# A change to a kernel

A Trainium2 kernel in raw Bass. Each change is traced through the code before it is run; then its result is given, and at the end why.

## The inputs

From the reference program:

~~~python
kernel_name = 'mk_seq_postln_d1_jaxref_r4_d4c86f'
_drawn_inputs = setup_inputs
def setup_inputs(seed: int=0):
    np.random.seed(seed)
    _w = jnp.asarray
    def _L0_attn_setup():
        import jax, jax.numpy as jnp
        import numpy as np
        B, T, D = (2, 512, 1024)
        H = 32
        HKV = 1
        HD = D // H
        key = jax.random.key(seed)
        ks = jax.random.split(key, 9)
        s = lambda fan_in: 1.0 / np.sqrt(fan_in)
        return {'x': jax.random.normal(ks[0], (B, T, D), dtype=jnp.float32), 'wq_w': jax.random.normal(ks[1], (H * HD, D), dtype=jnp.float32) * s(D), 'wq_b': jax.random.normal(ks[2], (H * HD,), dtype=jnp.float32) * 0.02, 'wk_w': jax.random.normal(ks[3], (HKV * HD, D), dtype=jnp.float32) * s(D), 'wk_b': jax.random.normal(ks[4], (HKV * HD,), dtype=jnp.float32) * 0.02, 'wv_w': jax.random.normal(ks[5], (HKV * HD, D), dtype=jnp.float32) * s(D), 'wv_b': jax.random.normal(ks[6], (HKV * HD,), dtype=jnp.float32) * 0.02, 'wo_w': jax.random.normal(ks[7], (D, H * HD), dtype=jnp.float32) * s(H * HD), 'wo_b': jax.random.normal(ks[8], (D,), dtype=jnp.float32) * 0.02}
    _L0_attn_in = _L0_attn_setup()
    def _L0_ffn_setup():
        import jax, jax.numpy as jnp
        import numpy as np
        FP8_MAX = 448.0
        EPS = 1e-12
        key = jax.random.key(seed)
        kx, kw = jax.random.split(key)
        x = jax.random.normal(kx, (8, 512, 1024), dtype=jnp.float32)
        weight = jax.random.normal(kw, (1024, 1024), dtype=jnp.float32) * 0.02
        return {'x': x, 'weight': weight}
    _L0_ffn_in = _L0_ffn_setup()
    _d = {'L0_attn_x': _L0_attn_in['x'], 'L0_attn_wq_w': _L0_attn_in['wq_w'], 'L0_attn_wq_b': _L0_attn_in['wq_b'], 'L0_attn_wk_w': _L0_attn_in['wk_w'], 'L0_attn_wk_b': _L0_attn_in['wk_b'], 'L0_attn_wv_w': _L0_attn_in['wv_w'], 'L0_attn_wv_b': _L0_attn_in['wv_b'], 'L0_attn_wo_w': _L0_attn_in['wo_w'], 'L0_attn_wo_b': _L0_attn_in['wo_b'], 'L0_ffn_weight': _L0_ffn_in['weight']}
    _x0 = _d['L0_attn_x']
    _d['L0_attn_x'] = jax.random.normal(jax.random.fold_in(jax.random.key(seed), 1), (2, 2048, 1024), dtype=_x0.dtype)
    del _x0
    return _d
def setup_inputs(seed=0):
    import zlib
    import numpy as np
    out = dict(_drawn_inputs(seed))
    spreads = {}
    factors = {'L0_attn_wq_b': 31.818, 'L0_attn_wk_b': 64.0, 'L0_attn_wo_b': 3.015}
    for name, (base, spread) in spreads.items():
        noise = np.random.default_rng([zlib.crc32(name.encode()), seed]).standard_normal(out[name].shape)
        drawn = base * np.exp(spread * noise) if base else spread * noise
        out[name] = jnp.asarray(drawn.astype(out[name].dtype))
    for name, factor in factors.items():
        out[name] = (out[name] * factor).astype(out[name].dtype)
    return out
~~~

## The kernel

This version passes the check below. Parts that the changes do not touch are left out, as marked.

~~~python
from contextlib import ExitStack
import concourse.bass as bass
from concourse import mybir
F32 = mybir.dt.float32
F32R = mybir.dt.float32r
BF16 = mybir.dt.bfloat16
I32 = mybir.dt.int32
ALU = mybir.AluOpType
ACT = mybir.ActivationFunctionType
AX = mybir.AxisListType
RMAX = bass.bass_isa.ReduceOp.max
P = 128
FP8_MAX = 448.0
# ... lines 14 to 17 left out
def build(nc, x_t, x, w_qkv, b_qkv, w_o, b_o, w_f, out, B, T, H):
    D = x.shape[1]
    HD = D // H
    KT = D // P
    NB = 512
    TB = B * T // NB
    JB = T // NB
    QT = NB // P
    TT = T // P
    TILES = B * TT
    HG = P // HD
    G = H // HG
    MT = G + 1
    NH = D // 512
    SR = 3 * HD
    SM = SR + 2
    SCALE = float(HD) ** -0.5
    SAFE_NORMS = (EXP_SAFE / SCALE) ** 2
    SLOTS = QT
    REPS = HD // HG
    FIXED = 4 + HG
    LN = 7
    LN2 = 6
    assert KT == B * G // 2
# ... lines 42 to 49 stand in the diff
    x_tiles = x.rearrange("(n p) d -> n p d", p=P)
    out_tiles = out.rearrange("(n p) d -> n p d", p=P)
    ctx = ExitStack()
    def sem(name):
        return ctx.enter_context(nc.semaphore(name))
    with ctx:
# ... lines 56 to 68 stand in the diff
            xt_raw = sb("xt_raw", [P, KT, NB], F32, s)
            xt_hi = sb("xt_hi", [P, 2, KT, NB], F32R, s)
            xt_lo0 = sb("xt_lo0", [P, KT, NB], F32R, s)
            with ExitStack() as s_stage:
                w_stage = sb("w_stage", [P, 2, KT, P], F32, s_stage)
# ... lines 74 to 91 stand in the diff
        with ExitStack() as s:
            wo_hi = sb("wo_hi", [P, KT, D], F32R, s)
# ... lines 94 to 125 stand in the diff
            wf_lo = sb("wf_lo", [P, KT, D], F32R, s)
            s.enter_context(nc.sbuf_tensor("res_place", [P, D], F32))
            wf = sb("wf", [P, KT, D], F32, s)
            x1 = sb("x1", [P, 4, D], F32, s)
            x_sim = sb("x_sim", [P, 2, D], F32, s)
            xs_hi = sb("xs_hi", [P, 2, KT, P], F32R, s)
            xs_lo = sb("xs_lo", [P, 2, KT, P], F32R, s)
            y2 = sb("y2", [P, 2, D], F32, s)
            stats2 = sb("stats2", [P, 2, NH, 6], F32, s)
            moments2 = sb("moments2", [P, 2, 4], F32, s)
        bank = ctx.enter_context(nc.psum_tensor("bank", [P, 8, 512], F32))
        Y_BANK, DEN_BANK, KV_BANK = 7, 6, 6
# ... lines 138 to 147 left out
        qkv_done = sem("qkv_done")
# ... lines 149 to 151 left out
        norm_read = sem("norm_read")
        hi_cut = sem("hi_cut")
        lo_cut = sem("lo_cut")
# ... lines 155 to 161 stand in the diff
        k_sq = sem("k_sq")
# ... lines 163 to 174 stand in the diff
        m_turned = sem("m_turned")
        m_hi_cut, m_lo_cut = sem("m_hi_cut"), sem("m_lo_cut")
        m_sent = sem("m_sent")
        attend_go = sem("attend_go")
        wo_in = [sem(f"wo_in{i}") for i in range(4)]
# ... lines 180 to 186 stand in the diff
        masked = sem("masked")
        pv_done = sem("pv_done")
        acc_done = sem("acc_done")
        den_done = sem("den_done")
        den_read = sem("den_read")
        spread_done = sem("spread_done")
# ... lines 193 to 199 left out
        end_in = [sem(f"end_in{t}") for t in range(QT)]
        res_ready = sem("res_ready")
        ln1 = sem("ln1")
        x1_sent = sem("x1_sent")
        end_sent = sem("end_sent")
        piece_in = sem("piece_in")
        piece_clip = sem("piece_clip")
        piece_sent = sem("piece_sent")
# ... lines 208 to 221 left out
        SEQ_GROUPS = JB * G
        def key_tiles(j):
            return QT * (j + 1)
        def group(b, j, gp, r):
            return b * SEQ_GROUPS + (j * G + r) + gp * 2
# ... lines 227 to 229 left out
        def projected(b, j, gp):
            return b * TT + (j - 1) * QT + gp
        def stored_alone(b, j, gp):
            return b * (TT - QT) + (j - 1) * QT + gp
        def first_query(j, t):
            return P * max(0, t - QT * j)
        def pairs_of_groups(eng, b, body):
            for j in range(JB):
                first, last = int(j == 0), int(j == JB - 1)
# ... lines 239 to 250 left out
        def wait_apart(eng, semaphore, value):
            eng.wait_ge(semaphore, value)
            eng.sem_inc(passed, 1)
        def one(ap):
            return ap.rearrange("p a n -> p (a n)")
# ... lines 256 to 259 left out
        def _(sp):
# ... lines 261 to 270 left out
            for m in range(1, MT):
                load_w(m)
            sp.dma_start(wf_tile[:], w_f[:, 0]).then_inc(wf_tile_in, 16)
            with sp.Fori(1, TB) as tb:
                for half in range(2):
                    k = slice(half * KT // 2, (half + 1) * KT // 2)
                    sp.wait_ge(xt_cut, tb * 2 + (half + 1))
                    sp.dma_start(xt_raw[:, k], x_t[bass.ds(tb, 1), :, k].rearrange("a p k n -> p (a k) n")).then_inc(xt_in, 16)
                    wait_apart(sp, xt_in, tb * 32 + 16 * (half + 1))
                sp.wait_ge(wf_tile_read, tb + 1)
                sp.dma_start(wf_tile[:], one(w_f[:, bass.ds(tb, 1)])).then_inc(wf_tile_in, 16)
# ... lines 282 to 290 stand in the diff
            sp.sem_inc(project_over, 1)
            needed = sp.value_load(flag[0:1, 0:1], min_val=0, max_val=1)
# ... lines 293 to 302 stand in the diff
                            head = bass.ds(hp * 2 + r, 1)
                            sp.wait_ge(m_turned, n + 1)
                            for rows, src in ((0, q_hi_m), (HD, q_lo_m), (2 * HD, q_hi_m)):
                                sp.dma_start(q_m[rows:rows + HD, r].bitcast(F32).rearrange("p (t n) -> p t n", n=NB),
# ... lines 307 to 345 stand in the diff
                pairs_of_groups(sp, b, body)
                for t in range(QT):
                    tile = projected(b, JB, t)
                    if t == 0:
# ... lines 350 to 356 stand in the diff
            sp.wait_ge(x1_sent, 16 * (TILES - B * QT + 1))
            for r in range(4):
                sp.dma_start(x1[:, r], x1_d[r]).then_inc(x1_in[r], 16)
            sp.wait_ge(end_sent, 16 * QT * (B + 1))
            with sp.Fori(1, TILES // 4) as i:
                for r in range(4):
                    sp.wait_ge(f_read, i * 4 + r + 1)
                    sp.dma_start(x1[:, r], x1_d[bass.ds(i * 4 + r, 1)].rearrange("a p d -> p (a d)")).then_inc(x1_in[r], 16)
# ... lines 365 to 367 left out
        def _(pool):
            pool.sem_inc(xt_cut, 2)
            nc.gpsimd.memset(ident[:], 0.0).then_inc(consts, 1)
            nc.gpsimd.memset(mask_bf[:], 0.0).then_inc(consts, 1)
# ... lines 372 to 375 left out
            nc.gpsimd.affine_select(out=ident[:], in_=ident[:], compare_op=ALU.not_equal, fill=1.0,
                                    base=0, pattern=[[-1, P]], channel_multiplier=1).then_inc(consts, 1)
            nc.gpsimd.affine_select(out=mask_bf[:], in_=mask_bf[:], compare_op=ALU.is_ge, fill=MASKED,
                                    base=0, pattern=[[-1, P]], channel_multiplier=1).then_inc(consts, 1)
            for h in range(HG):
                pool.wait_ge(consts, 7 + h)
# ... lines 382 to 387 stand in the diff
                wait_apart(pool, done, before + (NH + 2))
                nc.gpsimd.tensor_tensor(moments[:, 2:3], moments[:, 1:2], exponent[:], ALU.pow).then_inc(done, 1)
            def cut_x(i, r):
                tb = i * 2 + r
                wait_apart(pool, qkv_done, tb * MT + MT)
                if r == 1:
                    pool.wait_ge(w_cut, MT)
                for half in range(2):
                    k = slice(half * KT // 2, (half + 1) * KT // 2)
# ... lines 397 to 400 left out
                    nc.gpsimd.tensor_tensor(xt_lo[r][:, k], xt_raw[:, k], xt_hi[:, r, k].bitcast(F32), ALU.subtract).then_inc(xt_cut, 1)
            cut_x(0, 1)
            with pool.Fori(1, TB // 2) as i:
                for r in range(2):
                    cut_x(i, r)
# ... lines 406 to 428 stand in the diff
                    if j > 0:
                        tile = projected(b, j, gp)
                        wait_apart(pool, att_hi_cut, tile + 1)
                        heads = att[:, (j - 1) % 2 * G:(j - 1) % 2 * G + G, bass.ds(gp * P, P)]
                        nc.gpsimd.tensor_tensor(att_lo[:], heads, att_hi[:].bitcast(F32), ALU.subtract).then_inc(att_cut, 1)
                    for r in range(2):
                        n, s0 = group(b, j, gp, r), step(b, j, gp, r)
                        for i in range(QT):
                            t = QT * j + i
                            off = first_query(j, t)
                            wait_apart(pool, p_done, s0 * 2 + (2 * t + 4))
                            tri = prob[:, t % SLOTS, :, off:off + P]
                            nc.gpsimd.affine_select(out=tri, in_=tri, compare_op=ALU.is_ge, fill=0.0, base=0,
                                                    pattern=[[0, HG], [1, P]], channel_multiplier=-1).then_inc(masked, 1)
                        if j > 0 and r == 0:
                            pool.wait_ge(res_in, stored_alone(b, j, gp) * 16 + 16)
                            nc.gpsimd.tensor_tensor(res[:], res[:], bo[:], ALU.add).then_inc(res_ready, 1)
# ... lines 446 to 448 left out
                for t in range(QT):
                    tile = projected(b, JB, t)
                    pool.wait_ge(att_hi_cut, tile + 1)
                    heads = att[:, (JB - 1) % 2 * G:(JB - 1) % 2 * G + G, t * P:(t + 1) * P]
# ... lines 453 to 480 left out
        def _(act):
# ... lines 482 to 499 left out
            def send(tb, m):
                act.wait_ge(lo_cut, tb * G + (m + 3))
                rows = slice(m * P, (m + 1) * P)
                act.dma_start(q_hi_d[bass.ds(tb, 1), rows].rearrange("a p n -> p (a n)"), part_hi[:, m % 2].bitcast(F32)).then_inc(part_sent[m % 2], 16)
                act.dma_start(q_lo_d[bass.ds(tb, 1), rows].rearrange("a p n -> p (a n)"), part_lo[:, m % 2].bitcast(F32)).then_inc(part_sent[m % 2], 16)
            def add_bias(tb, m, at):
                act.wait_ge(qkv_done, tb * MT + (at + 1 + 2 * MT))
                if m == G:
                    nc.scalar.activation(one(kv[:, bass.ds(tb, 1)]), bank[:, KV_BANK], ACT.Identity, bias=bias[:, m:m + 1]).then_inc(raw_ready, 1)
                else:
                    u = tb * G + m
                    act.wait_ge(lo_cut, u + 1)
                    nc.scalar.activation(raw[:, m % 2], bank[:, m % 2], ACT.Identity, bias=bias[:, m:m + 1]).then_inc(raw_ready, 1)
                    act.wait_ge(norm_done, u + 1)
                    nc.scalar.activation(sq[:, m % 2], bank[:, m % 2], ACT.Square, bias=bias[:, m:m + 1]).then_inc(sq_ready, 1)
            with act.Fori(0, TB - 1) as tb:
                for m in range(MT):
                    add_bias(tb, m, m)
                    if m >= 1:
                        send(tb, m - 1)
            def square_keys(tb):
                act.wait_ge(centred, tb // JB + 1)
# ... lines 522 to 532 stand in the diff
                if m >= 1:
                    send(TB - 1, m - 1)
# ... lines 535 to 547 stand in the diff
            act.wait_ge(qkv_done, (TB + 2) * MT)
            act.dma_start(bo[:], b_o).then_inc(bo_in, 16)
            for k in range(4):
                upper_wo(k)
            for k in range(4, KT):
                act.wait_ge(wo_cut, k - 3)
# ... lines 554 to 558 left out
            with act.If(needed == 1):
                act.sem_inc(m_sent, 32 * JB)
                with act.Fori(0, B) as b:
                    with act.Fori(0, H) as h:
                        act.wait_ge(m_lo_cut, b * H + h + 2)
# ... lines 564 to 567 left out
            with act.Fori(0, B) as b:
                act.wait_ge(end_sent, b * (16 * QT) + 16 * QT)
                act.wait_ge(ln1, b * (TT * LN) + LN)
                def body(j, gp, first, last):
                    for r in range(2):
                        s0 = step(b, j, gp, r)
                        for t in range(key_tiles(j)):
                            off = first_query(j, t)
                            act.wait_ge(pv_done, s0 + (t + 1))
                            act.wait_ge(acc_done, s0 + (t + 1))
                            for p in range(2):
                                act.wait_ge(s_done, s0 * 2 + (2 * t + p + 2))
                                nc.scalar.activation(prob[:, t % SLOTS, 2 * p:2 * p + 2, off:NB], bank[:, 2 * p:2 * p + 2, off:NB],
                                                     ACT.Exp, scale=SCALE).then_inc(p_done, 1)
                            if t == 1 and not (first and r == 0):
                                act.wait_ge(pv_done, s0 + SLOTS)
                                nc.scalar.activation(group_before(j, gp, r), bank[:, 4 + (1 - r)], ACT.Copy).then_inc(pv_moved, 1)
                            if j > 0 and r == 0 and t == key_tiles(j) // 2 - 1:
# ... lines 586 to 591 stand in the diff
                nc.scalar.activation(att[:, (JB - 1) % 2 * G + G - 1], bank[:, 5], ACT.Copy).then_inc(pv_moved, 1)
                def end_store(t):
                    tile = projected(b, JB, t)
                    act.wait_ge(ln1, tile * LN + (LN + 6))
                    act.dma_start(x1_d[bass.ds(tile, 1)].rearrange("a p d -> p (a d)"), end_res[:, t]).then_inc(end_sent, 16)
                for t in range(QT):
                    act.wait_ge(att_ready, b * SEQ_GROUPS + (SEQ_GROUPS + 2))
                    act.wait_ge(y_done, projected(b, JB, t) * 2 + 2)
                    heads = att[:, (JB - 1) % 2 * G:(JB - 1) % 2 * G + G, t * P:(t + 1) * P]
                    nc.scalar.activation(end_hi[:, t % 2], heads, ACT.Copy).then_inc(att_hi_cut, 1)
# ... lines 602 to 628 left out
        def _(dve):
# ... lines 630 to 661 left out
            def cut_queries(tb, m, at):
# ... lines 663 to 670 left out
                if m == 1:
                    dve.wait_ge(wf_tile_in, tb * 16 + 16)
                    nc.vector.tensor_reduce(amax_w[:, bass.ds(tb, 1)], wf_tile[:], AX.X, ALU.max, apply_absolute_value=True).then_inc(wf_tile_read, 1)
            def sum_keys(tb, at):
                dve.wait_ge(raw_ready, tb * MT + (at + 3))
                nc.vector.reduce_sum(centre_part[0:SR, bass.ds(tb, 1)], one(kv[0:SR, bass.ds(tb, 1)]), AX.X).then_inc(k_summed, 1)
# ... lines 677 to 681 left out
            def centre_keys(b):
                keys = kv[0:SR, b * JB:(b + 1) * JB]
                dve.wait_ge(k_summed, TB + 2 * b)
                nc.vector.reduce_sum(centre[0:SR, b:b + 1], centre_part[0:SR, b * JB:(b + 1) * JB], AX.X).then_inc(k_summed, 1)
                dve.wait_ge(k_summed, TB + 2 * b + 1)
                nc.vector.tensor_scalar(centre[0:SR, b:b + 1], centre[0:SR, b:b + 1], 1.0 / T, None, ALU.mult).then_inc(k_summed, 1)
                dve.wait_ge(k_summed, TB + 2 * b + 2)
# ... lines 689 to 696 stand in the diff
            sum_keys(TB - 1, 0)
            for m in range(G):
                cut_queries(TB - 1, m, m + 1)
                if m < 2:
                    centre_keys(m)
                if m == 2:
                    dve.wait_ge(v_turned, 1)
                    nc.vector.tensor_copy(v_t[:].rearrange("p t q d -> p (t q d)"), bank[:, 4:6].rearrange("p a n -> p (a n)")).then_inc(v_copied, 1)
# ... lines 705 to 712 left out
            nc.vector.memset(small[:, 0:3], 0.0).then_inc(bound_steps, 1)
# ... lines 714 to 763 left out
            with dve.Fori(0, B) as b:
                def body(j, gp, first, last):
                    for r in range(2):
# ... lines 767 to 769 left out
                        for t in range(NT):
                            off = first_query(j, t)
                            if t >= 1:
                                dve.wait_ge(p_done, s0 * 2 + (2 * t + 4))
                                if t >= QT * j:
                                    dve.wait_ge(masked, n * QT + (t - QT * j + 1))
                                new = prob[:, t % SLOTS, :, off:NB]
                                if t == 1:
                                    if off > 0:
                                        nc.vector.tensor_copy(acc[:, r, :, 0:off], prob[:, 0, :, 0:off])
                                    nc.vector.tensor_tensor(acc[:, r, :, off:NB], prob[:, 0, :, off:NB], new, ALU.add).then_inc(acc_done, 2)
                                else:
                                    dve.wait_ge(acc_done, s0 + (t + SLOTS))
                                    nc.vector.tensor_tensor(acc[:, r, :, off:NB], acc[:, r, :, off:NB], new, ALU.add).then_inc(acc_done, 1)
                            if t == 2 and not (first and r == 0):
                                invert(n - 1)
                            if t == 3 and not (first and r == 0):
                                normalise_group(n - 1, group_before(j, gp, r))
# ... lines 788 to 796 stand in the diff
                                    add_residual(res[:], tile, 0, Y_BANK)
                                if r == 1 and t == min(NT // 2 + 4, NT - 1):
                                    add_residual(res[:], tile, 1, Y_BANK)
                                    dve.wait_ge(y_read, tile * 2 + 4)
                                    moments_of(res[:], stats[:, 0], moments[:, 0], ln1, tile * LN + LN)
                                if r == 1 and t == NT - 1:
                                    normalise(res[:], moments[:, 0], ln1, tile * LN + LN)
                                    largest(res[:], tile)
                pairs_of_groups(dve, b, body)
                invert(b * SEQ_GROUPS + (SEQ_GROUPS - 1))
                normalise_group(b * SEQ_GROUPS + (SEQ_GROUPS - 1), att[:, (JB - 1) % 2 * G + G - 1])
# ... lines 808 to 871 left out
        def _(pe):
# ... lines 873 to 886 left out
            def project(tb, r, m):
# ... lines 888 to 892 left out
                dst = bank[:, m % 2 if m < G else KV_BANK]
                for k in range(KT):
                    if k % (KT // 2) == 0:
                        pe.wait_ge(xt_cut, tb * 2 + (2 + k // (KT // 2) + 1))
                    for a, c in THREE:
                        last = nc.tensor.matmul(dst, (w_hi, w_lo)[a][:, m, k], (xt_hi[:, r], xt_lo[r])[c][:, k],
# ... lines 899 to 909 left out
            def turn_values():
                pe.wait_ge(raw_ready, (TB - 1) * MT + 3)
                for tt in range(TILES):
                    tb, q = tt // QT, tt % QT
                    last = nc.tensor.transpose(bank[:, 4 + tt // (TILES // 2), tt % (TILES // 2) * HD:(tt % (TILES // 2) + 1) * HD],
                                               kv[SR:P, tb, q * P:(q + 1) * P], ident[SR:P, SR:P])
                last.then_inc(v_turned, 1)
            def key_norm(tb):
# ... lines 918 to 920 left out
                nc.tensor.matmul(bank[:, 6 + tb % 2], head_sum[0:HD, :], k_square[0:HD, tb % 2], start=True, stop=True).then_inc(k_norm_done, 1)
# ... lines 922 to 932 left out
            pe.wait_ge(flag_ready, 1)
            needed = pe.value_load(flag[0:1, 0:1], min_val=0, max_val=1)
# ... lines 935 to 941 stand in the diff
                            pe.wait_ge(m_q_in[r], b * (48 * H // 2) + hp * 48 + 48)
                            for q in range(TT):
                                pe.wait_ge(m_s_read, n * TT + (q + 1))
                                if q == 0:
                                    pe.wait_ge(m_lo_cut, n + 1)
                                queries = q_m[:, r, q * P:(q + 1) * P]
                                for c in range(q // 4 + 1):
# ... lines 949 to 961 stand in the diff
                for i in range(len(todo) * part // parts, len(todo) * (part + 1) // parts):
                    k, a, c = todo[i]
                    last = nc.tensor.matmul(bank[:, y_bank], (hi, lo)[a][:, k], (wo_hi, wo_lo)[c][:, k, cols],
# ... lines 965 to 977 stand in the diff
                    for h in range(HG):
                        for c in range(QT):
                            last = nc.tensor.matmul(bank[c * HD:(c + 1) * HD, DEN_BANK, 0:P], head_col[:, h], acc[:, r, h, c * P:(c + 1) * P],
                                                    start=(h == 0), stop=(h == HG - 1), skip_group_check=True)
                    last.then_inc(den_done, 1)
                def spread_out(n):
                    pe.wait_ge(den_read, n + 1)
# ... lines 985 to 991 stand in the diff
                    NT = key_tiles(j)
                    for r in range(2):
                        n, s0 = group(b, j, gp, r), step(b, j, gp, r)
                        for t in range(NT):
                            if t + 1 < NT:
                                scores(s0, j, r, t + 1)
                            elif not (last_pair and r == 1):
                                pe.wait_ge(q_in, n * 64 + 128)
                                scores(s0 + NT, 0, 1 - r, 0)
                            off = first_query(j, t)
                            if t == 0:
                                pe.wait_ge(pv_moved, n + 1)
                            pe.wait_ge(p_done, s0 * 2 + (2 * t + 4))
# ... lines 1005 to 1011 stand in the diff
                                pe.wait_ge(acc_done, s0 + SLOTS)
                                denominators(n - 1, 1 - r)
                            if t == 3 and not (first and r == 0):
                                spread_out(n - 1)
                            if j > 0 and t in (window := projection_steps(j, r)):
                                if t == window[0]:
                                    tile = projected(b, j, gp)
                                    pe.wait_ge(wo_cut, KT)
                                    pe.wait_ge(att_cut, tile + 1)
                                    pe.wait_ge(y_read, tile * 2 + (r + 2))
                                half_projection(att_hi, att_lo, r, Y_BANK, t - window[0], len(window))
                pairs_of_groups(pe, b, body)
                pe.wait_ge(acc_done, (b + 1) * SEQ_STEPS + SLOTS)
# ... lines 1025 to 1036 left out
            def turn(r, n):
                pe.wait_ge(sim_ready, n * 2 + 2)
                pe.wait_ge(t_lo, n + 1)
                for k in range(KT):
                    last = nc.tensor.transpose(bank[:, 2 * (r % 2) + k // 4, (k % 4) * P:(k % 4 + 1) * P], x_sim[:, r % 2, k * P:(k + 1) * P], ident[:])
                last.then_inc(t_done, 1)
            def product(r, n):
                pe.wait_ge(t_lo, n + 3)
                pe.wait_ge(f_read, n + 3)
                for h in range(NH):
                    cols = slice(h * 512, (h + 1) * 512)
                    for k in range(KT):
                        pe.wait_ge(wf_cut, k + 1)
                        for a, c in THREE:
                            last = nc.tensor.matmul(bank[:, 4 + 2 * (r % 2) + h], (xs_hi, xs_lo)[a][:, r % 2, k], (wf_hi, wf_lo)[c][:, k, cols],
# ... lines 1052 to 1066 left out
def kernel(L0_attn_x, L0_attn_wq_w, L0_attn_wq_b, L0_attn_wk_w, L0_attn_wk_b, L0_attn_wv_w, L0_attn_wv_b,
# ... lines 1068 to 1072 left out
    B, T, D = x.shape
# ... lines 1074 to 1077 left out
    blocks = flat.reshape(-1, 512, kt, P).transpose(0, 3, 2, 1)
# ... lines 1079 to 1095 left out
~~~

## The check

Each version is built for the chip and then run in the instruction-level simulator with its race detector on. The run must end, and the outputs must be finite and agree with the reference within bounds. A version can fail by a data race, a semaphore race, a deadlock, NaN or inf, wrong values, a read of memory that it has not written, or a refusal by the build. The simulator fills memory that was never written with NaN and refuses most reads of bytes that still belong to an earlier tile.

## Change 1, to the kernel above

~~~diff
--- before.py
+++ after.py
@@ -42,8 +42,6 @@
     assert HG == 4 and NH == 2 and TB == KT and G == 2 * QT and JB % 2 == 0 and TILES % 4 == 0
     q_hi_d = nc.dram_tensor("q_hi_d", (TB, H * HD, NB), F32).ap()
     q_lo_d = nc.dram_tensor("q_lo_d", (TB, H * HD, NB), F32).ap()
-    k_st_d = nc.dram_tensor("k_st_d", (TB, SR, NB), F32).ap()
-    v_d = nc.dram_tensor("v_d", (TB, P, QT, HD), F32).ap()
     max_d = nc.dram_tensor("max_d", (2, TB, H, NB), F32).ap()
     wf_sim_d = nc.dram_tensor("wf_sim_d", (P, KT, D), F32).ap()
     x1_d = nc.dram_tensor("x1_d", (TILES, P, D), F32).ap()
@@ -56,13 +54,16 @@
         def sb(name, shape, dt=F32, stack=ctx):
             return stack.enter_context(nc.sbuf_tensor(name, shape, dt))
         ident = sb("ident", [P, P])
-        ident_bf = sb("ident_bf", [P, P], BF16)
-        mask_bf = sb("mask_bf", [P, P], BF16)
         amax_x = sb("amax_x", [P, TILES])
         amax_w = sb("amax_w", [P, KT])
         small = sb("small", [P, 32])
         exponent = sb("exponent", [P, 1])
         flag = sb("flag", [P, 1], I32)
+        v_t = sb("v_t", [P, TB, QT, HD])
+        head_col = sb("head_col", [P, HG, HD])
+        spread = sb("spread", [P, QT, P])
+        stats = sb("stats", [P, 2, NH, 6])
+        moments = sb("moments", [P, 2, 4])
         with ExitStack() as s:
             w_hi = sb("w_hi", [P, MT, KT, P], F32R, s)
             w_lo = sb("w_lo", [P, MT, KT, P], F32R, s)
@@ -74,18 +75,18 @@
             xt_lo1 = sb("xt_lo1", [P, KT, NB], F32R, s)
             kv = sb("kv", [P, TB, NB], F32, s)
             bias = sb("bias", [P, MT], F32, s)
+            ident_bf = sb("ident_bf", [P, P], BF16, s)
+            mask_bf = sb("mask_bf", [P, P], BF16, s)
             head_sum = sb("head_sum", [P, P], F32R, s)
             raw = sb("raw", [P, 2, NB], F32, s)
             sq = sb("sq", [P, 2, NB], F32R, s)
             part_hi = sb("part_hi", [P, 2, NB], F32R, s)
             part_lo = sb("part_lo", [P, 2, NB], F32R, s)
             wf_tile = sb("wf_tile", [P, D], F32, s)
-            v_t = sb("v_t", [P, TB, QT, HD], F32, s)
             norms = sb("norms", [P, TB, MT], F32, s)
             centre = sb("centre", [P, B], F32, s)
             centre_part = sb("centre_part", [P, TB], F32, s)
             zeros = sb("zeros", [P, NB], F32, s)
-            k_top = sb("k_top", [P, 2, NB], F32R, s)
             k_square = sb("k_square", [P, 2, NB], F32R, s)
             xt_lo = (xt_lo0, xt_lo1)
             wo_stage = xt_raw[:].rearrange("p (s a) n -> p s (a n)", s=4)
@@ -94,32 +95,26 @@
             bo = sb("bo", [P, D], F32, s)
             wo_lo = sb("wo_lo", [P, KT, D], F32R, s)
             res = sb("res", [P, D], F32, s)
+            att_hi = sb("att_hi", [P, KT, P], F32R, s)
+            att_lo = sb("att_lo", [P, KT, P], F32R, s)
+            r_den = sb("r_den", [P, P], F32, s)
+            s.enter_context(nc.sbuf_tensor("wo_stage_rest", [P, 2 * D - P], F32))
+            q_st = sb("q_st", [SM, 2, HG, NB], F32R, s)
             acc = sb("acc", [P, 2, HG, NB], F32, s)
+            keys = sb("keys", [SM, TB, NB], F32R, s)
             with ExitStack() as s_maxima:
                 q_m = sb("q_m", [SR, 2, T], F32R, s_maxima)
-                k_m = sb("k_m", [SR, T], F32R, s_maxima)
                 row_max = sb("row_max", [P, TT], F32, s_maxima)
                 max_hi = sb("max_hi", [TT, P], F32R, s_maxima)
                 max_lo = sb("max_lo", [TT, P], F32R, s_maxima)
-            k_st = sb("k_st", [SM, T], F32R, s)
-            v_sb = sb("v_sb", [P, TT, HD], F32, s)
-            q_st = sb("q_st", [SM, 2, HG, NB], F32R, s)
-            att = sb("att", [P, 2 * G, NB], F32, s)
             with ExitStack() as s_prob:
                 prob = sb("prob", [P, SLOTS, HG, NB], F32, s_prob)
             with ExitStack() as s_end:
-                end_res = sb("end_res", [P, QT, D], F32, s_end)
                 end_hi = sb("end_hi", [P, 2, KT, P], F32R, s_end)
                 end_lo = sb("end_lo", [P, 2, KT, P], F32R, s_end)
+                end_res = sb("end_res", [P, QT, D], F32, s_end)
             s.enter_context(nc.sbuf_tensor("prob_place", [P, SLOTS, HG, NB], F32))
-            head_col = sb("head_col", [P, HG, HD], F32, s)
-            spread = sb("spread", [P, QT, P], F32, s)
-            r_den = sb("r_den", [P, P], F32, s)
-            wf_piece = sb("wf_piece", [P, D], F32, s)
-            att_hi = sb("att_hi", [P, KT, P], F32R, s)
-            att_lo = sb("att_lo", [P, KT, P], F32R, s)
-            stats = sb("stats", [P, 2, NH, 6], F32, s)
-            moments = sb("moments", [P, 2, 4], F32, s)
+            att = sb("att", [P, 2 * G, NB], F32, s)
         with ExitStack() as s:
             wf_hi = sb("wf_hi", [P, KT, D], F32R, s)
             s.enter_context(nc.sbuf_tensor("bo_place", [P, D], F32))
@@ -155,7 +150,6 @@
         part_sent = [sem("part_sent0"), sem("part_sent1")]
         k_summed = sem("k_summed")
         centred = sem("centred")
-        k_top_cut = sem("k_top_cut")
         k_hi_cut = sem("k_hi_cut")
         k_lo_cut = sem("k_lo_cut")
         v_copied = sem("v_copied")
@@ -163,12 +157,10 @@
         k_norm_done = sem("k_norm_done")
         k_norm_read = sem("k_norm_read")
         v_turned = sem("v_turned")
-        kv_sent = sem("kv_sent")
         bound_steps = sem("bound_steps")
         bound_all = sem("bound_all")
         flag_ready = sem("flag_ready")
         project_over = sem("project_over")
-        m_k_in = sem("m_k_in")
         m_q_in = [sem("m_q_in0"), sem("m_q_in1")]
         m_s_done = sem("m_s_done")
         m_s_read = sem("m_s_read")
@@ -180,7 +172,6 @@
         wo_hi_cut, wo_cut = sem("wo_hi_cut"), sem("wo_cut")
         bo_in = sem("bo_in")
         fixed = sem("fixed")
-        kv_in = sem("kv_in")
         q_in = sem("q_in")
         s_done = sem("s_done")
         p_done = sem("p_done")
@@ -282,9 +273,21 @@
             sp.wait_ge(xt_cut, 2 * TB + 2)
             for k in range(4):
                 sp.dma_start(wo_stage[:, k], w_o[:, k]).then_inc(wo_in[k], 16)
+            q_hi_h = q_hi_d.rearrange("t (h p) n -> (t h) p n", p=HD)
+            q_lo_h = q_lo_d.rearrange("t (h p) n -> (t h) p n", p=HD)
+            max_h = max_d.rearrange("c t h n -> c (t h) n")
+            def load_queries(n, slot):
+                heads = bass.ds(n * HG, HG)
+                sp.dma_start(q_st[0:HD, slot].bitcast(F32), q_hi_h[heads].rearrange("h p n -> p h n")).then_inc(q_in, 16)
+                sp.dma_start(q_st[HD:2 * HD, slot].bitcast(F32), q_lo_h[heads].rearrange("h p n -> p h n")).then_inc(q_in, 16)
+                sp.dma_start(q_st[2 * HD:SR, slot].bitcast(F32), q_hi_h[heads].rearrange("h p n -> p h n")).then_inc(q_in, 16)
+            def load_maxima(n, slot):
+                sp.dma_start(q_st[SR:SM, slot].bitcast(F32), max_h[:, bass.ds(n * HG, HG)]).then_inc(q_in, 16)
+                wait_apart(sp, q_in, n * 64 + 64)
             for s in part_sent:
-                sp.wait_ge(s, 32 * (TB * G // 2 + 1))
-            sp.wait_ge(kv_sent, 16 * (B + 1))
+                sp.wait_ge(s, 32 * (G // 2 + 1))
+            sp.wait_ge(qkv_done, (TB + 1) * MT)
+            load_queries(0, 0)
             sp.wait_ge(zeros_sent, 32 * H * TB // P)
             sp.wait_ge(flag_ready, 1)
             sp.wait_ge(qkv_done, (TB + 2) * MT)
@@ -293,10 +296,10 @@
             with sp.If(needed == 1):
                 q_hi_m = q_hi_d.rearrange("t (h p) n -> h p t n", p=HD)
                 q_lo_m = q_lo_d.rearrange("t (h p) n -> h p t n", p=HD)
+                for s in part_sent:
+                    sp.wait_ge(s, 32 * (TB * G // 2 + 1))
                 with sp.Fori(0, B) as b:
                     blocks = bass.ds(b * JB, JB)
-                    sp.wait_ge(m_turned, b * H + 2)
-                    sp.dma_start(k_m[:].bitcast(F32).rearrange("r (t n) -> r t n", n=NB), k_st_d[blocks].rearrange("t r n -> r t n")).then_inc(m_k_in, 16)
                     with sp.Fori(0, H // 2) as hp:
                         for r in range(2):
                             n = b * H + r + hp * 2
@@ -307,39 +310,34 @@
                                              src[head, :, blocks].rearrange("a p t n -> (a p) t n")).then_inc(m_q_in[r], 16)
                 sp.wait_ge(m_sent, 32 * JB * (B * H + 1))
             sp.sem_inc(attend_go, 1)
-            q_hi_h = q_hi_d.rearrange("t (h p) n -> (t h) p n", p=HD)
-            q_lo_h = q_lo_d.rearrange("t (h p) n -> (t h) p n", p=HD)
-            max_h = max_d.rearrange("c t h n -> c (t h) n")
-            def load_q(n, slot):
-                heads = bass.ds(n * HG, HG)
-                sp.dma_start(q_st[0:HD, slot].bitcast(F32), q_hi_h[heads].rearrange("h p n -> p h n")).then_inc(q_in, 16)
-                sp.dma_start(q_st[HD:2 * HD, slot].bitcast(F32), q_lo_h[heads].rearrange("h p n -> p h n")).then_inc(q_in, 16)
-                sp.dma_start(q_st[2 * HD:SR, slot].bitcast(F32), q_hi_h[heads].rearrange("h p n -> p h n")).then_inc(q_in, 16)
-                sp.dma_start(q_st[SR:SM, slot].bitcast(F32), max_h[:, heads]).then_inc(q_in, 16)
-                wait_apart(sp, q_in, n * 64 + 64)
-            with sp.Fori(0, B) as b:
-                sp.wait_ge(den_done, b * SEQ_GROUPS + 2)
-                blocks = bass.ds(b * JB, JB)
-                sp.dma_start(k_st[0:SR].bitcast(F32).rearrange("r (t n) -> r t n", n=NB), k_st_d[blocks].rearrange("t r n -> r t n")).then_inc(kv_in, 16)
-                sp.dma_start(v_sb[:].rearrange("p (t q) d -> p t (q d)", q=QT), v_d[blocks].rearrange("t p q d -> p t (q d)")).then_inc(kv_in, 16)
-                load_q(b * SEQ_GROUPS, 0)
+            load_maxima(0, 0)
+            for b in range(B):
                 def body(j, gp, first, last):
                     if j == 0:
                         piece = b * (G // 2) + gp
                         sp.wait_ge(piece_sent, piece * 16 + 16)
-                        sp.dma_start(wf_piece[:], one(w_f[:, bass.ds(piece, 1)])).then_inc(piece_in, 16)
+                        if b > 0:
+                            sp.wait_ge(x1_sent, stored_alone(b, 1, 0) * 16 + 16)
+                            sp.wait_ge(ln1, (projected(b, 1, 0) - QT) * LN + LN)
+                        sp.dma_start(res[:], one(w_f[:, bass.ds(piece, 1)])).then_inc(piece_in, 16)
                     if j > 0:
                         tile = projected(b, j, gp)
                         sp.wait_ge(x1_sent, stored_alone(b, j, gp) * 16 + 16)
+                        if j == 1:
+                            sp.wait_ge(piece_sent, (b + 1) * (G // 2) * 16 + 16)
                         sp.wait_ge(ln1, tile * LN + LN)
                         sp.dma_start(res[:], x_tiles[bass.ds(tile, 1)].rearrange("a p d -> p (a d)")).then_inc(res_in, 16)
                     for r in range(2):
-                        if not (last and r == 1):
+                        if not (b == B - 1 and last and r == 1):
                             sp.wait_ge(s_done, step(b, j, gp, r) * 2 + 1)
-                            load_q(group(b, j, gp, r) + 1, 1 - r)
+                            load_queries(group(b, j, gp, r) + 1, 1 - r)
+                            load_maxima(group(b, j, gp, r) + 1, 1 - r)
+                        if b == 0 and first and r == 0:
+                            for s in part_sent:
+                                sp.wait_ge(s, 32 * (TB * G // 2 + 1))
                         if j == 0 and r == 0:
                             sp.wait_ge(piece_clip, piece * 2 + 2)
-                            sp.dma_start(one(wf_sim_d[:, bass.ds(piece, 1)]), wf_piece[:]).then_inc(piece_sent, 16)
+                            sp.dma_start(one(wf_sim_d[:, bass.ds(piece, 1)]), res[:]).then_inc(piece_sent, 16)
                     if j > 0:
                         sp.wait_ge(ln1, tile * LN + (LN + 6))
                         sp.dma_start(x1_d[bass.ds(tile, 1)].rearrange("a p d -> p (a d)"), res[:]).then_inc(x1_sent, 16)
@@ -350,7 +348,7 @@
                         sp.wait_ge(pv_done, (b + 1) * SEQ_STEPS + SLOTS)
                         sp.wait_ge(acc_done, (b + 1) * SEQ_STEPS + SLOTS)
                     sp.dma_start(end_res[:, t], x_tiles[bass.ds(tile, 1)].rearrange("a p d -> p (a d)")).then_inc(end_in[t], 16)
-            sp.wait_ge(den_done, B * SEQ_GROUPS + 2)
+            sp.wait_ge(spread_done, B * SEQ_GROUPS)
             sp.wait_ge(piece_sent, 16 * (KT + 1))
             for k in range(KT):
                 sp.dma_start(wf[:, k], wf_sim_d[:, k]).then_inc(wf_in[k], 16)
@@ -382,6 +380,13 @@
                 nc.gpsimd.memset(head_sum[h * HD:(h + 1) * HD, h * HD:(h + 1) * HD].bitcast(F32), 1.0).then_inc(consts, 1)
             pool.wait_ge(consts, 7 + HG)
             nc.gpsimd.tensor_copy(ident_bf[:], ident[:]).then_inc(consts, 1)
+            nc.gpsimd.memset(head_col[:], 0.0).then_inc(fixed, 1)
+            nc.gpsimd.memset(spread[:], 0.0).then_inc(fixed, 1)
+            pool.wait_ge(fixed, 2)
+            for h in range(HG):
+                nc.gpsimd.memset(head_col[:, h, h * REPS:(h + 1) * REPS], 1.0).then_inc(fixed, 1)
+            nc.gpsimd.affine_select(out=spread[:].rearrange("p c (h d) -> p (c h) d", d=HD), in_=spread[:].rearrange("p c (h d) -> p (c h) d", d=HD),
+                                    compare_op=ALU.not_equal, fill=1.0, base=0, pattern=[[-REPS, QT * HG], [0, HD]], channel_multiplier=1).then_inc(fixed, 1)
             def inverse_deviation(moments, done, before):
                 wait_apart(pool, done, before + (NH + 1))
                 nc.gpsimd.tensor_scalar(moments[:, 1:2], moments[:, 1:2], LN_EPS, None, ALU.add).then_inc(done, 1)
@@ -406,23 +411,12 @@
             for pair in range(TB // 2):
                 blocks = slice(2 * pair, 2 * pair + 2)
                 pool.wait_ge(k_sq, 2 * pair + 2)
-                if pair >= 1:
-                    pool.wait_ge(k_lo_cut, pair)
-                nc.gpsimd.tensor_copy(k_top[2 * HD:SR], kv[2 * HD:SR, blocks]).then_inc(k_top_cut, 1)
-                nc.gpsimd.tensor_copy(kv[0:2 * HD, blocks].bitcast(F32R), kv[0:2 * HD, blocks]).then_inc(k_hi_cut, 1)
+                nc.gpsimd.tensor_copy(keys[0:SR, blocks], kv[0:SR, blocks]).then_inc(k_hi_cut, 1)
+            nc.gpsimd.memset(keys[SR:SM].bitcast(F32), -1.0).then_inc(fixed, 1)
+            pool.wait_ge(fixed, FIXED)
             pool.wait_ge(bound_steps, 4)
             nc.gpsimd.partition_all_reduce(small[:, 3:6], small[:, 0:3], P, RMAX).then_inc(bound_all, 1)
             pool.wait_ge(attend_go, 1)
-            nc.gpsimd.memset(k_st[SR:SM].bitcast(F32), -1.0).then_inc(fixed, 1)
-            pool.wait_ge(fixed, 1)
-            nc.gpsimd.memset(head_col[:], 0.0).then_inc(fixed, 1)
-            nc.gpsimd.memset(spread[:], 0.0).then_inc(fixed, 1)
-            pool.wait_ge(fixed, 3)
-            for h in range(HG):
-                nc.gpsimd.memset(head_col[:, h, h * REPS:(h + 1) * REPS], 1.0).then_inc(fixed, 1)
-            nc.gpsimd.affine_select(out=spread[:].rearrange("p c (h d) -> p (c h) d", d=HD), in_=spread[:].rearrange("p c (h d) -> p (c h) d", d=HD),
-                                    compare_op=ALU.not_equal, fill=1.0, base=0, pattern=[[-REPS, QT * HG], [0, HD]], channel_multiplier=1).then_inc(fixed, 1)
-            pool.wait_ge(fixed, FIXED)
             pool.wait_ge(bo_in, 16)
             with pool.Fori(0, B) as b:
                 def body(j, gp, first, last):
@@ -522,11 +516,6 @@
                 if tb >= 2:
                     act.wait_ge(k_norm_done, tb - 1)
                 nc.scalar.activation(k_square[0:HD, tb % 2], kv[0:HD, tb], ACT.Square).then_inc(k_sq, 1)
-            def send_keys(b):
-                act.wait_ge(k_hi_cut, JB // 2 * (b + 1))
-                act.wait_ge(k_lo_cut, JB // 2 * (b + 1))
-                blocks = slice(b * JB, (b + 1) * JB)
-                act.dma_start(k_st_d[blocks].rearrange("t r n -> r t n"), kv[0:SR, blocks]).then_inc(kv_sent, 16)
             add_bias(TB - 1, G, 0)
             for m in range(G):
                 add_bias(TB - 1, m, m + 1)
@@ -535,13 +524,7 @@
                 if 2 <= m < 6:
                     square_keys(2 * m - 4)
                     square_keys(2 * m - 3)
-                if m == 3:
-                    act.wait_ge(v_copied, 1)
-                    act.dma_start(v_d.rearrange("t p q d -> p t (q d)"), v_t[:].rearrange("p t q d -> p t (q d)")).then_inc(kv_sent, 16)
-                if m == 6:
-                    send_keys(0)
             send(TB - 1, G - 1)
-            send_keys(1)
             def upper_wo(k):
                 act.wait_ge(wo_in[k % 4], 16 * (k // 4 + 1))
                 nc.scalar.activation(wo_hi[:, k], wo_stage[:, k % 4], ACT.Copy).then_inc(wo_hi_cut, 1)
@@ -586,6 +569,7 @@
                                 act.wait_ge(att_ready, b * SEQ_GROUPS + (j * G + 2))
                                 act.wait_ge(y_done, projected(b, j, gp) * 2 + 4)
                                 heads = att[:, (j - 1) % 2 * G:(j - 1) % 2 * G + G, bass.ds(gp * P, P)]
+                                act.wait_ge(wo_cut, KT)
                                 nc.scalar.activation(att_hi[:], heads, ACT.Copy).then_inc(att_hi_cut, 1)
                 pairs_of_groups(act, b, body)
                 act.wait_ge(pv_done, (b + 1) * SEQ_STEPS + SLOTS)
@@ -689,8 +673,8 @@
                 nc.vector.tensor_scalar(keys, keys, centre[0:SR, b:b + 1], None, ALU.subtract).then_inc(centred, 1)
             def lower_keys(pair):
                 blocks = slice(2 * pair, 2 * pair + 2)
-                dve.wait_ge(k_top_cut, pair + 1)
-                nc.vector.tensor_tensor(kv[2 * HD:SR, blocks].bitcast(F32R), kv[2 * HD:SR, blocks], k_top[2 * HD:SR].bitcast(F32), ALU.subtract).then_inc(k_lo_cut, 1)
+                dve.wait_ge(k_hi_cut, pair + 1)
+                nc.vector.tensor_tensor(keys[2 * HD:SR, blocks], kv[2 * HD:SR, blocks], keys[2 * HD:SR, blocks].bitcast(F32), ALU.subtract).then_inc(k_lo_cut, 1)
             def key_norm(tb):
                 dve.wait_ge(k_norm_done, tb + 1)
                 nc.vector.reduce_max(norms[:, tb, G:MT], bank[:, 6 + tb % 2], AX.X).then_inc(k_norm_read, 1)
@@ -788,9 +772,9 @@
                             if j == 0 and r == 0 and t == 2:
                                 piece = b * (G // 2) + gp
                                 dve.wait_ge(piece_in, piece * 16 + 16)
-                                nc.vector.tensor_scalar(wf_piece[:], wf_piece[:], small[:, 15:16], FP8_MAX, ALU.mult, ALU.min).then_inc(piece_clip, 1)
+                                nc.vector.tensor_scalar(res[:], res[:], small[:, 15:16], FP8_MAX, ALU.mult, ALU.min).then_inc(piece_clip, 1)
                                 dve.wait_ge(piece_clip, piece * 2 + 1)
-                                nc.vector.tensor_scalar(wf_piece[:], wf_piece[:], -FP8_MAX, None, ALU.max).then_inc(piece_clip, 1)
+                                nc.vector.tensor_scalar(res[:], res[:], -FP8_MAX, None, ALU.max).then_inc(piece_clip, 1)
                             if j > 0:
                                 tile = projected(b, j, gp)
                                 if r == 1 and t == 1:
@@ -935,7 +919,6 @@
             with pe.If(needed == 1):
                 pe.sem_inc(m_turned, 2)
                 with pe.Fori(0, B) as b:
-                    wait_apart(pe, m_k_in, b * 16 + 16)
                     with pe.Fori(0, H // 2) as hp:
                         for r in range(2):
                             n = b * H + r + hp * 2
@@ -949,13 +932,15 @@
                                     own = c == q // 4
                                     width = (q % 4 + 1) * P if own else 512
                                     dst = bank[:, 4 * (q % 2) + c]
-                                    nc.tensor.matmul(dst[:, 0:width], queries, k_m[:, c * 512:c * 512 + width], start=True, stop=not own)
+                                    nc.tensor.matmul(dst[:, 0:width], queries, one(keys[0:SR, bass.ds(b * JB + c, 1), 0:width]), start=True, stop=not own)
                                     if own:
                                         last = nc.tensor.matmul(dst[:, width - P:width], ident_bf[:], mask_bf[:], start=False, stop=True)
                                 last.then_inc(m_s_done, 1)
                             pe.wait_ge(m_s_read, n * TT + (TT + 2))
                             nc.tensor.transpose(bank[0:TT, 0, 0:P], row_max[:], ident[:]).then_inc(m_turned, 1)
             pe.wait_ge(fixed, FIXED)
+            pe.wait_ge(k_lo_cut, TB // 2)
+            pe.wait_ge(v_copied, 1)
             def half_projection(hi, lo, half, y_bank, part, parts):
                 todo = [(k, a, c) for k in range(KT) for a, c in THREE]
                 cols = slice(half * 512, (half + 1) * 512)
@@ -965,13 +950,13 @@
                                             start=(i == 0), stop=(i == len(todo) - 1), skip_group_check=True)
                 if part == parts - 1:
                     last.then_inc(y_done, 1)
-            with pe.Fori(0, B) as b:
+            for b in range(B):
                 def scores(s0, j, slot, t):
                     off = first_query(j, t)
                     for p in range(2):
                         pe.wait_ge(p_done, s0 * 2 + (2 * t + p + 1))
                         for h in (2 * p, 2 * p + 1):
-                            last = nc.tensor.matmul(bank[:, h, off:NB], k_st[:, t * P:(t + 1) * P], q_st[:, slot, h, off:NB], start=True, stop=True)
+                            last = nc.tensor.matmul(bank[:, h, off:NB], keys[:, b * JB + t // QT, t % QT * P:(t % QT + 1) * P], q_st[:, slot, h, off:NB], start=True, stop=True)
                         last.then_inc(s_done, 1)
                 def denominators(n, r):
                     pe.wait_ge(att_ready, n + 2)
@@ -985,7 +970,6 @@
                     for c in range(QT):
                         last = nc.tensor.matmul(bank[:, DEN_BANK, c * P:(c + 1) * P], spread[:, c], r_den[:], start=True, stop=True)
                     last.then_inc(spread_done, 1)
-                wait_apart(pe, kv_in, b * 32 + 32)
                 pe.wait_ge(q_in, b * (SEQ_GROUPS * 64) + 64)
                 scores(b * SEQ_STEPS, 0, 0, 0)
                 def body(j, gp, first, last_pair):
@@ -1005,7 +989,7 @@
                             if t >= QT * j:
                                 pe.wait_ge(masked, n * QT + (t - QT * j + 1))
                             for h in range(HG):
-                                last = nc.tensor.matmul(bank[h * HD:(h + 1) * HD, 4 + r, off:NB], v_sb[:, t], prob[:, t % SLOTS, h, off:NB],
+                                last = nc.tensor.matmul(bank[h * HD:(h + 1) * HD, 4 + r, off:NB], v_t[:, b * JB + t // QT, t % QT], prob[:, t % SLOTS, h, off:NB],
                                                         start=(t == 0), stop=(t == NT - 1), skip_group_check=True)
                             last.then_inc(pv_done, 1)
                             if t == 1 and not (first and r == 0):
~~~

### Trace

**Step 1. The hunks in order.**
- DRAM `k_st_d` and `v_d` go.
- `ident_bf` and `mask_bf` move into the first-phase stack. `v_t`, `head_col`, `spread`, `stats` and `moments` become permanent.
- `k_top` goes. The second phase is reordered, with `keys` [SM,TB,NB] replacing `k_m`/`k_st`, and `wf_piece` folded into `res`.
- Semaphores `k_top_cut`, `kv_sent`, `m_k_in` and `kv_in` go.
- SP: `load_q` splits into `load_queries`/`load_maxima`, with an early first load; `b` becomes a Python loop; the final wait becomes `spread_done`.
- Pool: fixed constants are built early, and keys are copied into `keys`.
- ACT: `send_keys` and the V store go; a `wo_cut` wait is added.
- DVE: lows go into `keys`, and the piece is clipped in `res`.
- PE: reads `keys`/`v_t`, with waits on `k_lo_cut` and `v_copied`.

**Step 2. Space.** Permanent: 512+128+32+128+4+4+4096+512+2048+96+32 = 7592 bytes. Phase 2: up to `res` 73728; att_hi 77824; att_lo 81920; r_den 82432; rest 90112; q_st 106496; acc 122880; keys 139264; prob_place 172032; att 204800. The sum is 212392, against 208 KiB = 212992 (the Trainium skill's SBUF page gives about that as usable). Padding the two 4-byte tensors to 32 adds 56. It fits by about 500 bytes. Phase 1 ends near 200044 + 7592, which is lower.

**Step 3. What lies under each phase 2 tensor.** Phase 1 offsets: w_hi 0, w_lo 36864, xt_raw 73728, xt_hi 90112, xt_lo0 122880, xt_lo1 139264, kv 155648, bias 172032, then ident_bf, mask_bf, head_sum, raw (~173092), sq, part_hi (~181284), part_lo (to ~189476), wf_tile, norms, zeros, k_square. So q_st = xt_hi slot 0, acc = slot 1, keys = xt_lo0, prob = xt_lo1 + kv, and att covers bias onward. att_hi, att_lo and r_den lie on wo_stage slots 0, 1 and 2.

**Step 4. Does the early Pool write of `keys` hit a live xt_lo0?** xt_lo0 serves even tb, the last being 6. Pool waits `k_sq`, from ACT after `centred`, from DVE after the key sums of tb 7, from `raw_ready` after tb 7's K/V projection. PE completes matmuls in order, so tb 6 is finished. Closed.

**Step 5. Does `load_queries(0,0)` hit a live xt_hi slot 0, or unwritten DRAM?** `qkv_done >= (TB+1)*MT` = 81. ACT's `tb*MT + (at+1+2*MT)` shows a base of 18, so 81 means tb 0..6 are complete; slot 0's last reader is tb 6. Each `part_sent` must reach 160: base 32 plus four sends of 32, which is tb 0 provided one buffer's sends never overlap. That reuse wait is in left-out lines. Groups 0 and 1 belong to tb 0. Group 2 loads only after the full wait of 1056 under `b == 0 and first and r == 0`.

**Step 6. Counts of `q_in`.** Group 0 gives 48 then 16; `wait_apart` demands 64 before the next load. The last b=0 body now loads group 32 into slot 0, and PE waits 2048+64 = 2112 = 33·64. `not (b == B - 1 and last and r == 1)` stops at group 63. Slot reuse: `s_done >= step*2+1`, base 1, means the previous group's scores are over. They agree.

**Step 7. Key values.** Pool rounds rows 0:96 into `keys`. DVE, after `k_hi_cut >= pair+1`, overwrites rows 64:96 with kv minus the rounded value: the same hi, hi, lo as before. `k_top` is gone and each pair has its own blocks of `keys`, so dropping Pool's `k_lo_cut` wait frees nothing unsafe. Both DVE inputs start at partition 64, the same quadrant. `centre_keys` has a local `keys`, while `lower_keys` reads the outer one. Rows 96:98 get -1. `fixed`: 2+4+1+1 = 8 = FIXED. `pool.wait_ge(fixed, 2)` can be met only by the two memsets.

**Step 8. The maxima branch reads `keys` before PE's `k_lo_cut` wait. Unordered?** PE first passes `flag_ready`. The flag follows DVE's `memset(small...)`, Pool's reduction and more DVE work. The calls of `lower_keys` and line of the flag are left out; printed order puts the key work in the loop before that memset. VectorE is strict FIFO, and the unsignalled `tensor_copy` into `acc` before `acc_done` relies on the same cover. The V copy out of banks 4 and 5 is printed before that memset too. row_max and max_hi now lie on kv tb 0; its readers are behind the same flag. The width-sliced `one(...)` merges a size-1 dim, as `q_hi_d[bass.ds(tb,1), rows]` does. Plausibly ordered.

**Step 9. Does `prob` hit a live kv?** Slots 2 and 3 lie on it. PE waits `k_lo_cut >= 4` before the first scores, so Pool copies and DVE lows are done; PE's own `turn_values` is earlier. Closed by `pe.wait_ge(k_lo_cut, TB // 2)`.

**Step 10. `att` over part_hi/part_lo and the masks.** Slots 4 to 8 cover the part buffers. Slot 4 is written during group 5; SP's full `part_sent` wait precedes group 2's load, hence its `q_in`. Slot 0 covers ident_bf, mask_bf and raw: their printed readers are behind the `pv_done`/`acc_done` that ACT waits on.

**Step 11. att_hi, att_lo, r_den over wo_stage.** `act.wait_ge(wo_cut, KT)` guards att_hi; att_lo follows `att_hi_cut`. r_den is written by DVE in `invert` with no new wait. The `wo_cut` producer is unseen; Pool's printed pre-loop code has none and ACT waits for it, so DVE is likely, ahead of its loop. Then DVE's own `acc_done` waits ahead of `invert` cover slot 2. This stays a small doubt.

**Step 12. `res` as the weight piece.** Base of `piece_sent` is 16. Piece p waits 16p+16. j=1 waits 80, all four b=0 pieces. For b=1, `x1_sent` 12·16+16 = 208 and `ln1` 12·7+7 = 91 mean tile 11 is stored and read. SP issues that store itself beforehand, so there is no cycle.

**Step 13. End buffers and phase 3.** end_hi/lo now use prob slots 0 and 1, after `pv_done` and `att_ready`; b=1's exp waits `end_sent` 128 and `ln1` 119. wf covers att_hi through q_st; `spread_done >= 64` is the last PE read of r_den and behind all earlier matmuls. Its base is unseen; one increment per group is printed. x_sim and xs_hi lie on keys, behind the x1 load. stats2 lies on end_res slot 0; formerly y2 lay there, so the unseen writer order matters, though y2 precedes stats2 naturally.

**Step 14. V.** `v_t` is permanent, and `pe.wait_ge(v_copied, 1)` precedes its reads; index `b*JB + t//QT, t%QT` matches tile order.

**Step 15. Weighing.** No certain fault was found. The riskiest new access is Pool and PE on `keys` over xt_lo0, closed by `k_sq` and `k_lo_cut`; next is r_den over wo_stage, resting on left-out lines. The forecast is a pass, with a data race as the main alternative.

Verdict before the run: it passes the check (chance of passing: 80 in 100).

### Result

The version passed the check. It also gave the right result on a Trainium2 chip.

## Why change 1 passed

A near version failed with a data race:

~~~text
RaceCondition: Single-core race (core 0)
WRITE(x1) without proper synchronization with prior op READ(r_den) which is PE instruction #9576, but this WRITE is only synchronized with PE instructions through #9572. The current op is SDMA packets on HWDGE queue of SP (qSPDynamicHW) engines 0,1,2,3,4,5,6,7,8,9,10,11,12,13,14,15 (#374 on engine 0).
Prior Instruction I-13215 :  PE Matmult out=[dt.float32@bank_set+3456:[[4096, 128], [1, 128]]] in=[dt.float32@r_den_set:[[128, 128], [1, 128]], dt.float32@spread_set+384:[[512, 128], [1, 128]]] start_tensor_calc=True stop_tensor_calc=True tile_size=(128, 128) tile_position=(0, 0)  update:S[spread_done]++1
[cut]
~~~

From that version to this one (the hunks that bear on the fault; 8 others are left out):

~~~diff
--- before.py
+++ after.py
@@ -94,13 +96,10 @@
             wo_lo = sb("wo_lo", [P, KT, D], F32R, s)
             res = sb("res", [P, D], F32, s)
-            acc = sb("acc", [P, 2, HG, NB], F32, s)
-            q_st = sb("q_st", [SM, 2, HG, NB], F32R, s)
-            r_den = sb("r_den", [P, P], F32, s)
-            wf_piece = sb("wf_piece", [P, D], F32, s)
             att_hi = sb("att_hi", [P, KT, P], F32R, s)
             att_lo = sb("att_lo", [P, KT, P], F32R, s)
-            stats = sb("stats", [P, 2, NH, 6], F32, s)
-            moments = sb("moments", [P, 2, 4], F32, s)
-            s.enter_context(nc.sbuf_tensor("xt_hi_rest", [P, 4 * D - (3 * D + P + 2 * NH * 6 + 8)], F32))
+            r_den = sb("r_den", [P, P], F32, s)
+            s.enter_context(nc.sbuf_tensor("wo_stage_rest", [P, 2 * D - P], F32))
+            q_st = sb("q_st", [SM, 2, HG, NB], F32R, s)
+            acc = sb("acc", [P, 2, HG, NB], F32, s)
             keys = sb("keys", [SM, TB, NB], F32R, s)
             with ExitStack() as s_maxima:
@@ -345,5 +349,5 @@
                         sp.wait_ge(acc_done, (b + 1) * SEQ_STEPS + SLOTS)
                     sp.dma_start(end_res[:, t], x_tiles[bass.ds(tile, 1)].rearrange("a p d -> p (a d)")).then_inc(end_in[t], 16)
-            sp.wait_ge(den_done, B * SEQ_GROUPS + 2)
+            sp.wait_ge(spread_done, B * SEQ_GROUPS)
             sp.wait_ge(piece_sent, 16 * (KT + 1))
             for k in range(KT):
~~~

The easiest place to break is the hand-over to the last phase, where SP loads over second-phase memory. By the printed sizes, `r_den` starts 81920 bytes into that region, the first bytes of `wf[:, 2]`. Its last readers are the four `spread_out` matmuls.

`sp.wait_ge(spread_done, B * SEQ_GROUPS)` demands 64, one increment per group on the last of those matmuls. TensorE matmuls complete in program order, as the Trainium skill's TensorE page states, so nothing earlier still reads.

The near version waited `den_done` at 66. That covers every denominator matmul but not the spread, which PE issues later, after `den_read`. There `acc`, `q_st` and then `r_den` followed `res`, putting `r_den` at 106496, where `x1` starts. The message names exactly this pair: the `x1` write is ordered through #9572, while #9576 reads `r_den` and `spread_set+384`, the c = 3 matmul. Four spread matmuls account for the gap.

The starting kernel has the same `den_done` wait; placement protected it, with `r_den` at 184832, beyond the last phase's end near 155800. The deciding rule, that a load over a tensor must be ordered after its last reader, here a PE matmul, is in the message.

The trace in hindsight. The forecast was right. Step 13 decided it: `spread_done >= 64` as the last PE read of `r_den`, with `wf` over att_hi through q_st. Recounted, 2 × 32 groups give 64, and the skill's program order covers earlier matmuls.

One detail of step 10 is off: by the offsets of step 3, `raw` runs from about 173092 to 177188, so it lies under `att` slots 0 to 2 and not under slot 0 alone; the forecast does not turn on it. The sums 7592, 204800 and 212392, and the values 81, 160, 1056, 2112, 208, 91, 128 and 119 all hold.

Step 11 guessed the `wo_cut` producer; steps 5, 8 and 13 leaned on left-out lines for buffer reuse, the flag's order, and `spread_done`'s base. The passing run reports no race there, and the build accepted the space of step 2. The chip result was right too.

To carry over. When a change moves a buffer under a later phase's load, check that the load's wait counts that buffer's last reader, here the spread matmuls rather than the denominators before them.
